# A change to a kernel

A Trainium2 kernel in Tile for eight cores. Each change is traced through the code before it is run; then its result is given, and at the end why.

## The kernel

This version passes the check below.

~~~python
import concourse.bass as bass
import concourse.tile as tile
from concourse import mybir
from concourse.masks import make_identity
BF = mybir.dt.bfloat16
F32 = mybir.dt.float32
F32R = mybir.dt.float32r
ALU = mybir.AluOpType
ACT = mybir.ActivationFunctionType
AX = mybir.AxisListType
ET = mybir.EngineType
RG = [list(range(8))]
EPS = 1e-5
BANKS = 8
W2_AT = (6500, 10000)
WS2_AT = 10600
WS_AT = 8000
W13_AT = (14500, 20000)
LAG_B = 7
NE = 16
INTER = 176
SH = 352
SHP = 384
HALF = 8 * INTER
def input_shard_spec():
    c8 = ("core_a", "core_b", "hbm")
    return {"x": (c8, None, None), "ctx_2048": (c8, None, None)}
def kernel(tc, ins, outs):
    nc = tc.nc
    W = {k.replace("L0_", ""): v for k, v in ins.items()}
    order = {ET.PE, ET.Activation, ET.DVE, ET.Pool, ET.SP}
    with tc.tile_pool(name="c", bufs=1) as cp, tc.tile_pool(name="w", bufs=2) as wp, tc.tile_pool(
        name="m", bufs=6
    ) as mp, tc.tile_pool(name="ps", bufs=BANKS, space=bass.MemoryType.PSUM) as pp, tc.manual_schedule(engines=order):
        body(nc, tc, W, outs[0], cp, wp, mp, pp)
class Plan:
    HOP = 200
    SAME = 130
    def __init__(self, banks):
        self.nodes, self.banks = [], banks
    def add(self, eng, dur, fn, deps=(), prio=0, take=0, at=0):
        n = dict(eng=eng, dur=dur, fn=fn, deps=list(deps), prio=prio, take=take, at=at, end=None, users=[])
        n["i"] = len(self.nodes)
        for d in n["deps"]:
            d["users"].append(n)
        self.nodes.append(n)
        return n
    def slot_time(self, live, take):
        need = sum(m["take"] for m in live) + take - self.banks
        if need <= 0:
            return 0, []
        done = sorted(
            (max(u["end"] for u in m["users"]), m["i"], m) for m in live if all(u["end"] is not None for u in m["users"])
        )
        out = []
        for end, _, m in done:
            out.append(m)
            need -= m["take"]
            if need <= 0:
                return end + self.HOP, out
        return None, out
    def run(self):
        free, order, live, todo = {}, [], [], list(self.nodes)
        while todo:
            ready = []
            for n in todo:
                if any(d["end"] is None for d in n["deps"]):
                    continue
                t = max(n["at"], free.get(n["eng"], 0))
                for d in n["deps"]:
                    gap = self.HOP if d["eng"] != n["eng"] else 0 if n["eng"] == "pe" else self.SAME
                    t = max(t, d["end"] + gap)
                if n["take"]:
                    ts, _ = self.slot_time(live, n["take"])
                    if ts is None:
                        continue
                    t = max(t, ts)
                ready.append(((t, n["prio"], n["i"]), n))
            assert ready, "no step can be placed"
            (t, _, _), n = min(
                (r for r in ready if not any(
                    m["eng"] == r[1]["eng"] and m["prio"] < r[1]["prio"] and k[0] < r[0][0] + r[1]["dur"]
                    for k, m in ready
                )),
                key=lambda r: r[0],
            )
            if n["take"]:
                for m in self.slot_time(live, n["take"])[1]:
                    live.remove(m)
                live.append(n)
            n["t"], n["end"] = t, t + n["dur"]
            free[n["eng"]] = n["end"]
            todo.remove(n)
            order.append(n)
        for n in sorted(order, key=lambda n: (n["t"], n["i"])):
            n["fn"]()
def body(nc, tc, W, out, cp, wp, mp, pp):
    v, s, g, pe = nc.vector, nc.scalar, nc.gpsimd, nc.tensor
    def ps(shape, dt, name):
        return pp.tile(shape, dt, name=name, tag="ps")
    xt = cp.tile([128, 2, 256], BF, name="xt")
    ct = cp.tile([128, 2, 256], BF, name="ct")
    nat = cp.tile([128, 3, 128], BF, name="nat")
    v.memset(nat[64:128], 0.0)
    thb = cp.tile([128, 1], BF, name="thb")
    v.memset(thb[64:128], 0.0)
    s.preload_act_table_set("natural_log_exp_and_others")
    nc.sync.dma_start(out=xt[:], in_=W["x"].rearrange("b p t -> p b t"))
    nc.sync.dma_start(out=nat[0:64, 1], in_=W["xattn_phi_w"][:, :])
    nc.sync.dma_start(out=ct[:], in_=W["ctx_2048"].rearrange("b p t -> p b t"))
    nc.sync.dma_start(out=nat[0:64, 0], in_=W["xattn_theta_w"][:, :])
    nc.sync.dma_start(out=nat[0:64, 2], in_=W["xattn_g_w"][:, :])
    ident = cp.tile([128, 128], BF, name="ident")
    make_identity(nc, ident[:])
    gb_bc = cp.tile([128, 64], BF, name="gb_bc")
    outb = cp.tile([128, 1], BF, name="outb")
    ow_n = cp.tile([128, 64], BF, name="ow_n")
    gam = cp.tile([64, 256], BF, name="gam")
    bet = cp.tile([64, 256], BF, name="bet")
    Wg_n = cp.tile([16, 256], BF, name="Wg_n")
    g.dma_start(out=thb[0:64], in_=W["xattn_theta_b"][:].unsqueeze(1))
    g.dma_start(out=gb_bc[:], in_=W["xattn_g_b"][:].unsqueeze(0).to_broadcast([128, 64]))
    g.dma_start(out=ow_n[:], in_=W["xattn_out_w"][:, :])
    g.dma_start(out=bet[:], in_=W["xattn_ln_beta"][:, :])
    g.dma_start(out=gam[:], in_=W["xattn_ln_gamma"][:, :])
    g.dma_start(out=outb[:], in_=W["xattn_out_b"][:].unsqueeze(1))
    g.dma_start(out=Wg_n[:], in_=W["ffn_Wg"][:, :])
    W2n = cp.tile([128, NE, 2, INTER], BF, name="W2n")
    Ws2n = cp.tile([128, 2, SH], BF, name="Ws2n")
    Ws1T = cp.tile([128, 2, SHP], BF, name="Ws1T")
    Ws3T = cp.tile([128, 2, SHP], BF, name="Ws3T")
    W1T = cp.tile([128, 2, NE * INTER], BF, name="W1T")
    W3T = cp.tile([128, 2, NE * INTER], BF, name="W3T")
    def load_w2(h):
        nc.sync.dma_start(
            out=W2n[:, 8 * h : 8 * h + 8].rearrange("p e r i -> p e (r i)"),
            in_=W["ffn_W2"].rearrange("e (p r) i -> p e (r i)", r=2)[:, 8 * h : 8 * h + 8],
        )
    def load_w13(h):
        for t, n in ((W1T, "ffn_W1"), (W3T, "ffn_W3")):
            nc.sync.dma_start_transpose(
                out=t[:, :, h * HALF : (h + 1) * HALF],
                in_=W[n].rearrange("e i d -> (e i) d")[h * HALF : (h + 1) * HALF, :],
            )
    load_w2(0)
    for t, n in ((Ws1T, "ffn_Ws1"), (Ws3T, "ffn_Ws3")):
        v.memset(t[:, :, SH:SHP], 0.0)
        nc.sync.dma_start_transpose(out=t[:, :, 0:SH], in_=W[n][:, :])
    load_w2(1)
    nc.sync.dma_start(
        out=Ws2n[:].rearrange("p r i -> p (r i)"), in_=W["ffn_Ws2"].rearrange("(p r) i -> p (r i)", r=2)
    )
    load_w13(0)
    load_w13(1)
    epsb = cp.tile([128, 1], F32, name="epsb")
    v.memset(epsb[:], EPS)
    avg = cp.tile([128, 128], F32, name="avg")
    v.memset(avg[:], 1.0 / 128.0)
    gm8 = [cp.tile([128, 8], F32, name=f"gm8_{b}") for b in range(2)]
    gx = [cp.tile([128, 2, 66], F32R, name=f"gx{b}") for b in range(2)]
    for b in range(2):
        v.memset(gm8[b][:], -1.0)
        v.memset(gx[b][:, :, 64:66].bitcast(F32), 1.0)
    identf = cp.tile([128, 128], F32, name="identf")
    v.tensor_copy(identf[:], ident[:])
    xc = cp.tile([128, 2, 256], F32, name="xc")
    g.tensor_tensor(out=xc[:], in0=xt[:], in1=ct[:], op=ALU.add)
    g.tensor_scalar(out=xc[:], in0=xc[:], scalar1=outb[:], scalar2=None, op0=ALU.add)
    P = Plan(BANKS)
    T = {}
    def sb(name, shape, dt):
        T[name] = cp.tile(shape, dt, name=name)
        return T[name]
    W2T = cp.tile([128, 22, 256], BF, name="W2T")
    Ws2T = cp.tile([128, 3, 256], BF, name="Ws2T")
    W2r = cp.tile([128, 2, NE, INTER], BF, name="W2r")
    w2_ready = {}
    def chunk(key, srcs, dst, n, at, deps, prio):
        def f():
            T[key] = ps([128, 2, 2, 128], BF, "w2p")
            for jj, pair in enumerate(srcs):
                for r in range(2):
                    pe.transpose(T[key][0:n, jj, r], pair[r], ident[:])
        def e():
            s.copy(dst.rearrange("i j (p r) -> i j r p", r=2), T[key][0:n, 0 : len(srcs)])
        a = P.add("pe", 107 * 2 * len(srcs), f, deps, prio, take=1, at=at)
        w2_ready[key] = P.add("act", 478 if len(srcs) == 2 else 264, e, [a], prio)
    for h in range(2):
        relay = []
        for q in (2 * h, 2 * h + 1):
            def f(q=q):
                v.tensor_copy(
                    W2r[:, :, 4 * q : 4 * q + 4].rearrange("p r e i -> p e r i"), W2n[:, 4 * q : 4 * q + 4]
                )
            relay.append(P.add("dve", 435, f, prio=40, at=W2_AT[h]))
        for j0 in range(0, 11, 2):
            srcs = [
                [W2r[:, r, 8 * h : 8 * h + 8].rearrange("p e i -> p (e i)")[:, j : HALF : 11] for r in range(2)]
                for j in range(j0, min(j0 + 2, 11))
            ]
            chunk(("r", h, j0), srcs, W2T[:, 11 * h + j0 : 11 * h + j0 + len(srcs)], 128, W2_AT[h], relay, 50)
    for j0, nj, n in ((0, 2, 128), (2, 1, 96)):
        srcs = [[Ws2n[:, r, 128 * j : 128 * j + n] for r in range(2)] for j in range(j0, j0 + nj)]
        chunk(("s", j0), srcs, Ws2T[0:n, j0 : j0 + nj], n, WS2_AT, [], 50)
    thT = cp.tile([128, 128], BF, name="thT")
    phT = cp.tile([128, 128], F32R, name="phT")
    gT = cp.tile([128, 64], F32R, name="gT")
    owT = cp.tile([64, 128], F32R, name="owT")
    WgT = cp.tile([128, 2, NE], F32R, name="WgT")
    thbp = cp.tile([128, 1], F32, name="thbp")
    nbet = cp.tile([64, 256], F32, name="nbet")
    betr = cp.tile([64, 256], F32R, name="betr")
    def small(key, fpe, shape, fact, at, prio, eng="act"):
        def f():
            T[key] = ps(shape, BF, key)
            fpe(T[key])
        a = P.add("pe", 107, f, [], prio, take=1, at=at)
        return P.add(eng, 158, lambda: fact(T[key]), [a], prio)
    w_ph = small(
        "wph", lambda t: pe.transpose(t[:], nat[:, 1], ident[:]), [128, 128], lambda t: s.copy(phT[:], t[:]), 3300, 1
    )
    w_th = small(
        "wth", lambda t: pe.transpose(t[:], nat[:, 0], ident[:]), [128, 128], lambda t: v.tensor_copy(thT[:], t[:]),
        3700, 2, "dve",
    )
    w_g = small(
        "wg", lambda t: pe.transpose(t[:], nat[:, 2], ident[:]), [128, 128], lambda t: s.copy(gT[:], t[:, 0:64]),
        4000, 3,
    )
    w_ow = small(
        "wow", lambda t: pe.transpose(t[:], ow_n[:], ident[:]), [64, 128], lambda t: s.copy(owT[:], t[:]), 5000, 30
    )
    def fwg(t):
        for k in range(2):
            pe.transpose(t[:, k], Wg_n[:, 128 * k : 128 * k + 128], ident[0:16, 0:16])
    w_wg = small("wwg", fwg, [128, 2, NE], lambda t: s.copy(WgT[:], t[:]), 7500, 30)
    w_thb = P.add("dve", 70, lambda: v.tensor_copy(thbp[:], thb[:]), at=3500, prio=2)
    w_nb = P.add(
        "dve", 200, lambda: v.tensor_scalar(out=nbet[:], in0=bet[:], scalar1=-1.0, scalar2=None, op0=ALU.mult),
        at=6500, prio=30,
    )
    w_br = P.add("dve", 200, lambda: v.tensor_copy(betr[:], bet[:]), at=6500, prio=30)
    def batch(b):
        pr = [10, 20][b]
        d = {}
        def t(name, shape, dt):
            d[name] = cp.tile(shape, dt, name=f"{name}{b}")
            return d[name]
        def p(name, shape, dt=F32):
            d[name] = ps(shape, dt, name)
            return d[name]
        def add(eng, dur, fn, deps, **kw):
            return P.add(eng, dur, fn, deps, kw.pop("prio", pr), **kw)
        def rstd(key, src, deps, scale=1.0):
            def f1():
                t(key + "l", [128, 1], F32)
                s.activation(out=d[key + "l"][:], in_=src(), func=ACT.Ln, bias=epsb[:], scale=scale)
            def f2():
                t(key, [128, 1], F32)
                s.activation(out=d[key][:], in_=d[key + "l"][:], func=ACT.Exp, scale=-0.5)
            return add("act", 94, f2, [add("act", 188, f1, deps)])
        def f():
            t("st1", [128, 6], F32)
            v.bn_stats(out=d["st1"][:], in_=xt[:, b])
        n = add("dve", 335, f, [], at=2300)
        def f():
            t("mv1", [128, 2], F32)
            v.bn_aggr(out=d["mv1"][:], in_=d["st1"][:])
        n = add("dve", 75, f, [n])
        n = rstd("r1", lambda: d["mv1"][:, 1:2], [n])
        def f():
            t("xn", [128, 256], F32R)
            v.tensor_scalar(
                out=d["xn"][:], in0=xt[:, b], scalar1=d["mv1"][:, 0:1], scalar2=d["r1"][:], op0=ALU.subtract,
                op1=ALU.mult,
            )
        xn = add("dve", 323, f, [n])
        def f():
            pe.matmul(p("thp", [128, 256])[:], thT[:], ct[:, b], start=True, stop=True)
        n = add("pe", 213, f, [w_th], take=1, at=3000)
        def f():
            s.activation(out=t("th", [128, 256], F32R)[:], in_=d["thp"][:], func=ACT.Identity, bias=thbp[:])
        th = add("act", 358, f, [n, w_thb])
        def f():
            pe.matmul(p("php", [128, 256])[:], phT[:], d["xn"][:], start=True, stop=True)
        n = add("pe", 373, f, [xn, w_ph], take=1)
        ph = add("dve", 331, lambda: v.tensor_copy(t("ph", [128, 256], F32R)[:], d["php"][:]), [n])
        def f():
            p("gp", [128, 2, 64])
            for k in range(2):
                pe.matmul(d["gp"][:, k], d["xn"][:, k * 128 : k * 128 + 128], gT[:], start=True, stop=True)
        n = add("pe", 426, f, [xn, w_g], take=1, prio=pr + 1)
        def f():
            v.tensor_tensor(
                out=gx[b][:, :, 0:64], in0=d["gp"][:], in1=gb_bc[:].unsqueeze(1).to_broadcast([128, 2, 64]),
                op=ALU.add,
            )
        gxn = add("dve", 202, f, [n], prio=pr + 1)
        def f():
            p("sc", [128, 2, 256])
            for k in range(2):
                pe.matmul(d["sc"][:, k], d["th"][:, k * 128 : k * 128 + 128], d["ph"][:], start=True, stop=True)
        n = add("pe", 540, f, [th, ph], take=1)
        def f():
            v.tensor_reduce(out=t("negm", [128, 2], BF)[:], in_=d["sc"][:], axis=AX.X, op=ALU.max, negate=True)
        ng = add("dve", 598, f, [n])
        def f():
            p("sT", [128, 2, 256])
            for k in range(2):
                pe.matmul(
                    d["sT"][:, k], d["ph"][:, k * 128 : k * 128 + 128], d["th"][:], start=(k == 0), stop=False,
                    skip_group_check=True,
                )
        st = add("pe", 426, f, [th, ph], take=1, prio=pr + 1)
        def f():
            for k in range(2):
                for j in range(2):
                    pe.matmul(
                        d["sT"][:, k, j * 128 : j * 128 + 128],
                        d["negm"][:, j : j + 1].to_broadcast([128, 128]),
                        ident[:],
                        start=False,
                        stop=(k == 1 and j == 1),
                        skip_group_check=True,
                    )
        n = add("pe", 428, f, [st, ng])
        n = add(
            "act", 478,
            lambda: s.activation(out=t("ex", [128, 2, 256], F32R)[:], in_=d["sT"][:], func=ACT.Exp), [n, st],
        )
        def f():
            p("tp", [128, 2, 66])
            for j in range(2):
                for k in range(2):
                    pe.matmul(
                        d["tp"][:, j], d["ex"][:, k, j * 128 : j * 128 + 128], gx[b][:, k], start=(k == 0),
                        stop=(k == 1),
                    )
        tp = add("pe", 853, f, [n, gxn], take=1)
        n = add("dve", 77, lambda: v.reciprocal(t("ri", [128, 2], F32)[:], d["tp"][:, :, 64]), [tp])
        def f():
            v.tensor_tensor(
                out=t("tx", [128, 2, 64], F32)[:], in0=d["tp"][:, :, 0:64],
                in1=d["ri"][:].unsqueeze(2).to_broadcast([128, 2, 64]), op=ALU.mult,
            )
        tx = add("dve", 202, f, [n, tp])
        def f():
            p("hp", [64, 256])
            for j in range(2):
                pe.transpose(d["hp"][:, j * 128 : j * 128 + 128], d["tx"][:, j], identf[:])
        hp = add("pe", 530, f, [tx], take=1)
        n = add(
            "dve", 202,
            lambda: v.bn_stats(out=t("st", [128, 6], F32)[:], in_=d["tx"][:].rearrange("p a l -> p (a l)")), [tx],
        )
        n = add("dve", 75, lambda: v.bn_aggr(out=t("mv", [128, 2], F32)[:], in_=d["st"][:]), [n])
        def f():
            mv = d["mv"]
            v.scalar_tensor_tensor(
                out=mv[:, 1:2], in0=mv[:, 0:1], scalar=mv[:, 0:1], in1=mv[:, 1:2], op0=ALU.mult, op1=ALU.add
            )
        n = add("dve", 130, f, [n])
        mvn = add(
            "pe", 426, lambda: pe.matmul(p("mvp", [128, 2])[:], avg[:], d["mv"][:], start=True, stop=True), [n], take=1
        )
        me = add("dve", 67, lambda: v.tensor_copy(t("me", [128, 2], F32)[:], d["mvp"][:]), [mvn])
        def f():
            v.scalar_tensor_tensor(
                out=t("nv", [128, 1], F32)[:], in0=d["me"][:, 0:1], scalar=d["me"][:, 0:1], in1=d["me"][:, 1:2],
                op0=ALU.mult, op1=ALU.subtract,
            )
        n = add("dve", 130, f, [me])
        rs = rstd("rs", lambda: d["nv"][:], [n], scale=-1.0)
        def f():
            v.scalar_tensor_tensor(
                out=t("ha", [64, 256], F32)[:], in0=d["hp"][:], scalar=d["me"][0:64, 0:1], in1=gam[:],
                op0=ALU.subtract, op1=ALU.mult,
            )
        ha = add("dve", 396, f, [me, hp], prio=pr + 1)
        def f():
            v.scalar_tensor_tensor(
                out=t("hr", [64, 256], F32R)[:], in0=d["ha"][:], scalar=d["rs"][0:64], in1=nbet[:], op0=ALU.mult,
                op1=ALU.max,
            )
        hr = add("dve", 396, f, [ha, rs, w_nb])
        wb = add(
            "pe", 373, lambda: pe.matmul(p("wt", [128, 256])[:], owT[:], betr[:], start=True, stop=False),
            [w_br, w_ow, ha], take=1, prio=pr + 2,
        )
        n = add("pe", 373, lambda: pe.matmul(d["wt"][:], owT[:], d["hr"][:], start=False, stop=True), [hr, wb])
        def f():
            v.tensor_tensor(out=t("x1", [128, 256], F32)[:], in0=d["wt"][:], in1=xc[:, b], op=ALU.add)
        x1 = add("dve", 335, f, [n, wb])
        n = add("dve", 335, lambda: v.bn_stats(out=t("st2", [128, 6], F32)[:], in_=d["x1"][:]), [x1])
        n = add("dve", 75, lambda: v.bn_aggr(out=t("mv2", [128, 2], F32)[:], in_=d["st2"][:]), [n])
        n = rstd("r2", lambda: d["mv2"][:, 1:2], [n])
        def f():
            v.tensor_scalar(
                out=t("n2", [128, 256], F32)[:], in0=d["x1"][:], scalar1=d["mv2"][:, 0:1], scalar2=d["r2"][:],
                op0=ALU.subtract, op1=ALU.mult,
            )
        n = add("dve", 323, f, [n])
        def f():
            p("np", [128, 2, 128])
            for k in range(2):
                pe.transpose(d["np"][:, k], d["n2"][:, k * 128 : k * 128 + 128], identf[:])
        n = add("pe", 530, f, [n], take=1)
        nr = add("act", 264, lambda: s.copy(t("nr", [128, 2, 128], F32R)[:], d["np"][:]), [n])
        nb = add("dve", 331, lambda: v.tensor_copy(t("nb", [128, 2, 128], BF)[:], d["np"][:]), [n])
        def f():
            p("lg", [128, NE])
            for k in range(2):
                pe.matmul(d["lg"][:], d["nr"][:, k], WgT[:, k], start=(k == 0), stop=(k == 1))
        lg = add("pe", 426, f, [nr, w_wg], take=1)
        n = add(
            "dve", 81,
            lambda: v.tensor_reduce(out=t("nm", [128, 1], F32)[:], in_=d["lg"][:], axis=AX.X, op=ALU.max, negate=True),
            [lg],
        )
        def f():
            t("e", [128, NE], F32)
            t("se", [128, 1], F32)
            s.activation(out=d["e"][:], in_=d["lg"][:], func=ACT.Exp, bias=d["nm"][:], accum_out=d["se"][:])
        e = add("act", 251, f, [n, lg])
        g8 = gm8[b]
        def f():
            v.tensor_reduce(out=g8[:, 0:4], in_=d["e"][:].rearrange("p (g m) -> p g m", g=4), axis=AX.X, op=ALU.max)
        n = add("dve", 85, f, [e])
        n = add("dve", 77, lambda: v.max(out=t("gt", [128, 8], F32)[:], in_=g8[:]), [n])
        def f():
            v.scalar_tensor_tensor(
                out=t("mk", [128, 4, 4], F32)[:],
                in0=g8[:, 0:4].unsqueeze(2).to_broadcast([128, 4, 4]),
                scalar=d["gt"][:, 1:2],
                in1=d["e"][:].rearrange("p (g m) -> p g m", g=4),
                op0=ALU.is_ge,
                op1=ALU.mult,
            )
        n = add("dve", 146, f, [n])
        rse = add("dve", 75, lambda: v.reciprocal(t("rse", [128, 1], F32)[:], d["se"][:]), [e], prio=pr + 1)
        n = add(
            "dve", 85, lambda: v.max(out=t("t8", [128, 8], F32)[:], in_=d["mk"][:].rearrange("p g m -> p (g m)")), [n]
        )
        def f():
            mk2 = d["mk"][:].rearrange("p g m -> p (g m)")
            v.scalar_tensor_tensor(
                out=t("c0", [128, NE], F32)[:], in0=mk2, scalar=d["t8"][:, 3:4], in1=mk2, op0=ALU.is_ge, op1=ALU.mult
            )
        n = add("dve", 146, f, [n])
        def f():
            v.tensor_scalar(
                out=t("c1", [128, NE, 16], BF)[:], in0=d["c0"][:].unsqueeze(2).to_broadcast([128, NE, 16]),
                scalar1=d["rse"][:], scalar2=None, op0=ALU.mult,
            )
        n = add("dve", 263, f, [n, rse])
        def f():
            p("cb", [128, 2, 128])
            for h in range(2):
                pe.matmul(
                    d["cb"][:, h], d["c1"][:, 8 * h : 8 * h + 8].rearrange("p e q -> p (e q)"), ident[:], start=True,
                    stop=True,
                )
        n = add("pe", 214, f, [n], take=1)
        cw = add("dve", 331, lambda: v.tensor_copy(t("cw", [128, 2, 128], BF)[:], d["cb"][:]), [n])
        return d, nb, e, cw
    B = [batch(b) for b in range(2)]
    silu_set = P.add("act", 1283, lambda: s.preload_act_table_set("silu_and_others"), [B[0][2], B[1][2]], 5)
    def lhs1(wt, k, tl):
        kind, i = tl
        if kind == "s":
            return wt[:, k, 128 * i : 128 * i + 128]
        h, j = divmod(i, 11)
        return wt[:, k, h * HALF + j : (h + 1) * HALF : 11]
    gs = [("s", 0), ("s", 1), ("s", 2)]
    gr = [[("r", 11 * h + a + q) for q in range(n)] for h in range(2) for a, n in ((0, 4), (4, 4), (8, 3))]
    gate = cp.tile([128, 2], BF, name="gate")
    every = [cp.tile([128, 8, 256], BF, name=f"every{b}") for b in range(2)]
    link = {}
    COL = 0.54
    def unit(b, gi, grp, prio):
        d, nb, _, cw = B[b]
        n = len(grp)
        u = {}
        def f():
            u["p1"] = ps([128, 4, 128], F32, "p1")
            u["p3"] = ps([128, 4, 128], F32, "p3")
            for key, wa, wb in (("p1", W1T, Ws1T), ("p3", W3T, Ws3T)):
                for q, tl in enumerate(grp):
                    for k in range(2):
                        pe.matmul(
                            u[key][:, q], lhs1(wb if tl[0] == "s" else wa, k, tl), d["nb"][:, k], start=(k == 0),
                            stop=(k == 1),
                        )
        if grp[0][0] == "s":
            at = WS_AT
        else:
            at = W13_AT[grp[0][1] // 11]
        l1 = P.add("pe", int(n * 512 * COL), f, [nb], prio, take=2, at=at)
        def f():
            u["sl"] = mp.tile([128, 4, 128], BF, name="sl")
            s.activation(out=u["sl"][:, 0:n], in_=u["p1"][:, 0:n], func=ACT.Silu)
        a = P.add("act", 110 + 92 * n, f, [l1, silu_set], prio)
        def f():
            u["hm"] = mp.tile([128, 4, 128], BF, name="hm")
            v.tensor_tensor(out=u["hm"][:, 0:n], in0=u["sl"][:, 0:n], in1=u["p3"][:, 0:n], op=ALU.mult)
        a = P.add("dve", 70 + 133 * n, f, [a, l1], prio)
        if grp[0][0] == "r":
            half = grp[0][1] // 11
            def f():
                u["hw"] = mp.tile([128, 4, 128], BF, name="hw")
                v.tensor_tensor(
                    out=u["hw"][:, 0:n],
                    in0=u["hm"][:, 0:n],
                    in1=d["cw"][:, half].unsqueeze(1).to_broadcast([128, n, 128]),
                    op=ALU.mult,
                )
            a = P.add("dve", 70 + 67 * n, f, [a, cw], prio)
            w2 = [w2_ready["r", i // 11, i % 11 // 2 * 2] for _, i in grp]
        else:
            w2 = [w2_ready["s", 0], w2_ready["s", 2]]
        def f():
            hw = u["hw"] if grp[0][0] == "r" else u["hm"]
            if gi == 0:
                d["y"], d["n"] = ps([128, 256], F32, "y"), 0
            for q, (kind, i) in enumerate(grp):
                if kind == "s":
                    kk = 96 if i == 2 else 128
                    l, r = hw[0:kk, q], Ws2T[0:kk, i]
                else:
                    l, r = hw[:, q], W2T[:, i]
                pe.matmul(d["y"][:], l, r, start=(d["n"] == 0), stop=(d["n"] == 24))
                d["n"] += 1
        deps = [a] + w2 + ([u0[b]] if gi else [])
        l2 = P.add("pe", int(n * 256 * COL), f, deps, prio - 0.5, take=0 if gi else 1)
        if gi == 0:
            u0[b] = l2
        return l1, l2, u
    u0 = {}
    seqs = [[gs] + gr, gr + [gs]]
    last = []
    for b in range(2):
        for gi, grp in enumerate(seqs[b]):
            l1, l2, u = unit(b, gi, grp, 60 + 2 * gi + (0 if b == 0 else LAG_B))
            if b == 0 and gi == 4:
                def f(u=u):
                    v.tensor_copy(gate[:], u["p3"][:, 0, 0:2])
                    for t in every:
                        v.tensor_copy(t[:, 0, 0:2], gate[:])
                    link["cc"] = tc.collective(
                        replica_groups=RG, shared_outs=[t[:] for t in every], sems=2,
                    )
                    link["c"] = link["cc"].__enter__()
                ready = P.add("dve", 200, f, [l1], 55)
        last.append(l2)
    for b in range(2):
        d = B[b][0]
        def f(b=b, d=d):
            d["o"] = cp.tile([128, 256], BF, name=f"o{b}")
            v.tensor_tensor(out=d["o"][:], in0=d["y"][:], in1=d["x1"][:], op=ALU.add)
            c = link["c"]
            d["inc"] = c.remote_dma_broadcast_einops(
                every[b][:], d["o"][:], remote_sem=c.sems[b], repeat="R p f -> S p R f"
            )
        a = P.add("dve", 335, f, [last[b], u0[b], ready], 4)
        def f(b=b, d=d):
            c = link["c"]
            c.wait_inc(c.sems[b], d["inc"], acquire=[every[b][:]])
            nc.sync.dma_start(out=out.rearrange("(r two) p d -> two p r d", two=2)[b], in_=every[b][:])
        P.add("sp", 500, f, [a], 4)
    P.run()
    link["cc"].__exit__(None, None, None)
~~~

## The check

Each version is built for the chip and then run in the instruction-level simulator with its race detector on. The run must end, and the outputs must be finite and agree with the reference within bounds. A version can fail by a data race, a semaphore race, a deadlock, NaN or inf, wrong values, a read of memory that it has not written, or a refusal by the build. The simulator fills memory that was never written with NaN and refuses most reads of bytes that still belong to an earlier tile. Tile gives a tile its slot at its first write; tiles of one tag take their slots in the order in which the code first writes them, while other ready work may be reordered; a deadlock over slots is found when the kernel is built. The race detector takes semaphore waits and drains, with what follows from them, as order. Queue order serves between TensorE's matmuls and transposes, except in the row-tile case below; on another engine it does not order a compute instruction's write after an earlier compute instruction's read, whatever the distance. It also counts as data races, when nothing orders them, two engines on one PSUM bank and 32-partition quadrant, reads included; two matmuls from different row tiles of one tiling mode into one bank and quadrant; and two Pool instructions in which different Q7 cores both read or both write the same 16 partitions, the cores being counted from each operand's start partition. A wait on an engine's compute instruction covers its earlier compute instructions. Most reads of SBUF or PSUM bytes last written under another tensor's name are refused, padding included.

## Change 1, to the kernel above

~~~diff
--- before.py
+++ after.py
@@ -1,3 +1,4 @@
+import math
 import concourse.bass as bass
 import concourse.tile as tile
 from concourse import mybir
@@ -36,6 +37,7 @@
 class Plan:
     HOP = 200
     SAME = 130
+    SLACK = 150
     def __init__(self, banks):
         self.nodes, self.banks = [], banks
     def add(self, eng, dur, fn, deps=(), prio=0, take=0, at=0):
@@ -79,7 +81,7 @@
             assert ready, "no step can be placed"
             (t, _, _), n = min(
                 (r for r in ready if not any(
-                    m["eng"] == r[1]["eng"] and m["prio"] < r[1]["prio"] and k[0] < r[0][0] + r[1]["dur"]
+                    m["eng"] == r[1]["eng"] and m["prio"] < r[1]["prio"] and k[0] + self.SLACK < r[0][0] + r[1]["dur"]
                     for k, m in ready
                 )),
                 key=lambda r: r[0],
@@ -105,8 +107,9 @@
     thb = cp.tile([128, 1], BF, name="thb")
     v.memset(thb[64:128], 0.0)
     s.preload_act_table_set("natural_log_exp_and_others")
-    nc.sync.dma_start(out=xt[:], in_=W["x"].rearrange("b p t -> p b t"))
+    nc.sync.dma_start(out=xt[:, 0], in_=W["x"][0])
     nc.sync.dma_start(out=nat[0:64, 1], in_=W["xattn_phi_w"][:, :])
+    nc.sync.dma_start(out=xt[:, 1], in_=W["x"][1])
     nc.sync.dma_start(out=ct[:], in_=W["ctx_2048"].rearrange("b p t -> p b t"))
     nc.sync.dma_start(out=nat[0:64, 0], in_=W["xattn_theta_w"][:, :])
     nc.sync.dma_start(out=nat[0:64, 2], in_=W["xattn_g_w"][:, :])
@@ -154,8 +157,12 @@
     load_w13(1)
     epsb = cp.tile([128, 1], F32, name="epsb")
     v.memset(epsb[:], EPS)
-    avg = cp.tile([128, 128], F32, name="avg")
-    v.memset(avg[:], 1.0 / 128.0)
+    avg = cp.tile([128, 128], F32R, name="avg")
+    v.memset(avg[:].bitcast(F32), 1.0 / 16384.0)
+    ebase = cp.tile([128, NE], F32, name="ebase")
+    v.memset(ebase[:], math.e)
+    mhalf = cp.tile([128, 1], F32, name="mhalf")
+    v.memset(mhalf[:], -0.5)
     gm8 = [cp.tile([128, 8], F32, name=f"gm8_{b}") for b in range(2)]
     gx = [cp.tile([128, 2, 66], F32R, name=f"gx{b}") for b in range(2)]
     for b in range(2):
@@ -262,7 +269,7 @@
         def f():
             t("st1", [128, 6], F32)
             v.bn_stats(out=d["st1"][:], in_=xt[:, b])
-        n = add("dve", 335, f, [], at=2300)
+        n = add("dve", 335, f, [], at=(2120, 2700)[b])
         def f():
             t("mv1", [128, 2], F32)
             v.bn_aggr(out=d["mv1"][:], in_=d["st1"][:])
@@ -296,74 +303,87 @@
                 op=ALU.add,
             )
         gxn = add("dve", 202, f, [n], prio=pr + 1)
-        def f():
-            p("sc", [128, 2, 256])
-            for k in range(2):
-                pe.matmul(d["sc"][:, k], d["th"][:, k * 128 : k * 128 + 128], d["ph"][:], start=True, stop=True)
-        n = add("pe", 540, f, [th, ph], take=1)
-        def f():
-            v.tensor_reduce(out=t("negm", [128, 2], BF)[:], in_=d["sc"][:], axis=AX.X, op=ALU.max, negate=True)
-        ng = add("dve", 598, f, [n])
-        def f():
-            p("sT", [128, 2, 256])
-            for k in range(2):
+        t("negm", [128, 2], BF)
+        ng = []
+        for j in range(2):
+            def f(j=j):
+                p(f"sc{j}", [128, 256])
+                pe.matmul(d[f"sc{j}"][:], d["th"][:, j * 128 : j * 128 + 128], d["ph"][:], start=True, stop=True)
+            n = add("pe", 320 if j == 0 else 213, f, [th, ph], take=1)
+            def f(j=j):
+                v.tensor_reduce(
+                    out=d["negm"][:, j : j + 1], in_=d[f"sc{j}"][:], axis=AX.X, op=ALU.max, negate=True
+                )
+            ng.append(add("dve", 335, f, [n]))
+        t("ex", [128, 2, 256], F32R)
+        ex = []
+        for k in range(2):
+            def f(k=k):
+                p(f"sT{k}", [128, 256])
                 pe.matmul(
-                    d["sT"][:, k], d["ph"][:, k * 128 : k * 128 + 128], d["th"][:], start=(k == 0), stop=False,
+                    d[f"sT{k}"][:], d["ph"][:, k * 128 : k * 128 + 128], d["th"][:], start=True, stop=False,
                     skip_group_check=True,
                 )
-        st = add("pe", 426, f, [th, ph], take=1, prio=pr + 1)
-        def f():
-            for k in range(2):
-                for j in range(2):
+            st = add("pe", 213, f, [th, ph], take=1, prio=pr + 1)
+            ms = []
+            for j in range(2):
+                def f(k=k, j=j):
                     pe.matmul(
-                        d["sT"][:, k, j * 128 : j * 128 + 128],
+                        d[f"sT{k}"][:, j * 128 : j * 128 + 128],
                         d["negm"][:, j : j + 1].to_broadcast([128, 128]),
                         ident[:],
                         start=False,
-                        stop=(k == 1 and j == 1),
+                        stop=(j == 1),
                         skip_group_check=True,
                     )
-        n = add("pe", 428, f, [st, ng])
-        n = add(
-            "act", 478,
-            lambda: s.activation(out=t("ex", [128, 2, 256], F32R)[:], in_=d["sT"][:], func=ACT.Exp), [n, st],
-        )
-        def f():
-            p("tp", [128, 2, 66])
+                ms.append(add("pe", 107, f, [st, ng[j]]))
+            def f(k=k):
+                s.activation(out=d["ex"][:, k], in_=d[f"sT{k}"][:], func=ACT.Exp)
+            ex.append(add("act", 265, f, ms + [st]))
+        tps = []
+        for k in range(2):
             for j in range(2):
-                for k in range(2):
+                def f(k=k, j=j):
+                    if (k, j) == (0, 0):
+                        p("tp", [128, 2, 66])
                     pe.matmul(
                         d["tp"][:, j], d["ex"][:, k, j * 128 : j * 128 + 128], gx[b][:, k], start=(k == 0),
-                        stop=(k == 1),
+                        stop=(k == 1), skip_group_check=True,
                     )
-        tp = add("pe", 853, f, [n, gxn], take=1)
-        n = add("dve", 77, lambda: v.reciprocal(t("ri", [128, 2], F32)[:], d["tp"][:, :, 64]), [tp])
+                tps.append(add("pe", 213, f, [ex[k], gxn] + tps[:1], take=0 if tps else 1))
+        n = add("dve", 77, lambda: v.reciprocal(t("ri", [128, 2], F32)[:], d["tp"][:, :, 64]), tps)
         def f():
             v.tensor_tensor(
                 out=t("tx", [128, 2, 64], F32)[:], in0=d["tp"][:, :, 0:64],
                 in1=d["ri"][:].unsqueeze(2).to_broadcast([128, 2, 64]), op=ALU.mult,
             )
-        tx = add("dve", 202, f, [n, tp])
-        def f():
-            p("hp", [64, 256])
-            for j in range(2):
+        tx = add("dve", 202, f, [n] + tps)
+        hps = []
+        for j in range(2):
+            def f(j=j):
+                if j == 0:
+                    p("hp", [64, 256])
                 pe.transpose(d["hp"][:, j * 128 : j * 128 + 128], d["tx"][:, j], identf[:])
-        hp = add("pe", 530, f, [tx], take=1)
-        n = add(
+            hps.append(add("pe", 265, f, [tx] + hps, take=1 - j, prio=pr + 2))
+        t("mv", [128, 2], F32R)
+        n1 = add(
             "dve", 202,
-            lambda: v.bn_stats(out=t("st", [128, 6], F32)[:], in_=d["tx"][:].rearrange("p a l -> p (a l)")), [tx],
+            lambda: v.tensor_reduce(
+                out=d["mv"][:, 0:1], in_=d["tx"][:].rearrange("p a l -> p (a l)"), axis=AX.X, op=ALU.add
+            ), [tx],
         )
-        n = add("dve", 75, lambda: v.bn_aggr(out=t("mv", [128, 2], F32)[:], in_=d["st"][:]), [n])
-        def f():
-            mv = d["mv"]
-            v.scalar_tensor_tensor(
-                out=mv[:, 1:2], in0=mv[:, 0:1], scalar=mv[:, 0:1], in1=mv[:, 1:2], op0=ALU.mult, op1=ALU.add
-            )
-        n = add("dve", 130, f, [n])
-        mvn = add(
-            "pe", 426, lambda: pe.matmul(p("mvp", [128, 2])[:], avg[:], d["mv"][:], start=True, stop=True), [n], take=1
-        )
-        me = add("dve", 67, lambda: v.tensor_copy(t("me", [128, 2], F32)[:], d["mvp"][:]), [mvn])
+        def f():
+            s.activation(
+                out=t("sq", [128, 128], BF)[:], in_=d["tx"][:].rearrange("p a l -> p (a l)"), func=ACT.Square,
+                accum_out=d["mv"][:, 1:2],
+            )
+        n2 = add("act", 250, f, [tx])
+        def f():
+            pe.matmul(p("mvp", [128, 2])[:], avg[:], d["mv"][:], start=True, stop=True)
+        mvn = add("pe", 213, f, [n1, n2], take=1)
+        def f():
+            v.tensor_copy(t("me", [128, 2], F32)[:], d["mvp"][:])
+        me = add("dve", 67, f, [mvn])
         def f():
             v.scalar_tensor_tensor(
                 out=t("nv", [128, 1], F32)[:], in0=d["me"][:, 0:1], scalar=d["me"][:, 0:1], in1=d["me"][:, 1:2],
@@ -376,52 +396,86 @@
                 out=t("ha", [64, 256], F32)[:], in0=d["hp"][:], scalar=d["me"][0:64, 0:1], in1=gam[:],
                 op0=ALU.subtract, op1=ALU.mult,
             )
-        ha = add("dve", 396, f, [me, hp], prio=pr + 1)
-        def f():
-            v.scalar_tensor_tensor(
-                out=t("hr", [64, 256], F32R)[:], in0=d["ha"][:], scalar=d["rs"][0:64], in1=nbet[:], op0=ALU.mult,
-                op1=ALU.max,
-            )
-        hr = add("dve", 396, f, [ha, rs, w_nb])
+        ha = add("dve", 396, f, [me] + hps, prio=pr + 1)
         wb = add(
-            "pe", 373, lambda: pe.matmul(p("wt", [128, 256])[:], owT[:], betr[:], start=True, stop=False),
-            [w_br, w_ow, ha], take=1, prio=pr + 2,
+            "pe", 373,
+            lambda: pe.matmul(
+                p("wt", [128, 256])[:], owT[:], betr[:], start=True, stop=False, skip_group_check=True
+            ),
+            [w_br, w_ow, mvn], take=1, prio=pr + 2,
         )
-        n = add("pe", 373, lambda: pe.matmul(d["wt"][:], owT[:], d["hr"][:], start=False, stop=True), [hr, wb])
-        def f():
-            v.tensor_tensor(out=t("x1", [128, 256], F32)[:], in0=d["wt"][:], in1=xc[:, b], op=ALU.add)
-        x1 = add("dve", 335, f, [n, wb])
-        n = add("dve", 335, lambda: v.bn_stats(out=t("st2", [128, 6], F32)[:], in_=d["x1"][:]), [x1])
-        n = add("dve", 75, lambda: v.bn_aggr(out=t("mv2", [128, 2], F32)[:], in_=d["st2"][:]), [n])
-        n = rstd("r2", lambda: d["mv2"][:, 1:2], [n])
+        t("hr", [64, 256], F32R)
+        t("x1", [128, 256], F32)
+        t("st2", [128, 2, 6], F32)
+        bns = []
+        for j in range(2):
+            sl = slice(128 * j, 128 * j + 128)
+            def f(sl=sl):
+                v.scalar_tensor_tensor(
+                    out=d["hr"][:, sl], in0=d["ha"][:, sl], scalar=d["rs"][0:64], in1=nbet[:, sl], op0=ALU.mult,
+                    op1=ALU.max,
+                )
+            n = add("dve", 263, f, [ha, rs, w_nb])
+            def f(sl=sl, j=j):
+                pe.matmul(
+                    d["wt"][:, sl], owT[:], d["hr"][:, sl], start=False, stop=True, skip_group_check=True
+                )
+            n = add("pe", 213, f, [n, wb])
+            def f(sl=sl):
+                v.tensor_tensor(out=d["x1"][:, sl], in0=d["wt"][:, sl], in1=xc[:, b, sl], op=ALU.add)
+            x1 = add("dve", 200, f, [n, wb])
+            bns.append(add("dve", 200, lambda sl=sl, j=j: v.bn_stats(out=d["st2"][:, j], in_=d["x1"][:, sl]), [x1]))
+        n = add("dve", 75, lambda: v.bn_aggr(out=t("mv2", [128, 2], F32)[:], in_=d["st2"][:]), bns)
+        if b == 0:
+            r2 = rstd("r2", lambda: d["mv2"][:, 1:2], [n])
+        else:
+            def f():
+                g.tensor_scalar(
+                    out=t("r2v", [128, 1], F32)[:], in0=d["mv2"][:, 1:2], scalar1=EPS, scalar2=None, op0=ALU.add
+                )
+                g.tensor_tensor(out=t("r2", [128, 1], F32)[:], in0=d["r2v"][:], in1=mhalf[:], op=ALU.pow)
+            r2 = add("pool", 800, f, [n])
         def f():
             v.tensor_scalar(
                 out=t("n2", [128, 256], F32)[:], in0=d["x1"][:], scalar1=d["mv2"][:, 0:1], scalar2=d["r2"][:],
                 op0=ALU.subtract, op1=ALU.mult,
             )
-        n = add("dve", 323, f, [n])
-        def f():
-            p("np", [128, 2, 128])
-            for k in range(2):
+        n2 = add("dve", 323, f, [r2])
+        t("nb", [128, 2, 128], BF)
+        t("nr", [128, 2, 128], F32R)
+        nps, nbs, nrs = [], [], []
+        for k in range(2):
+            def f(k=k):
+                if k == 0:
+                    p("np", [128, 2, 128])
                 pe.transpose(d["np"][:, k], d["n2"][:, k * 128 : k * 128 + 128], identf[:])
-        n = add("pe", 530, f, [n], take=1)
-        nr = add("act", 264, lambda: s.copy(t("nr", [128, 2, 128], F32R)[:], d["np"][:]), [n])
-        nb = add("dve", 331, lambda: v.tensor_copy(t("nb", [128, 2, 128], BF)[:], d["np"][:]), [n])
+            nps.append(add("pe", 265, f, [n2] + nps, take=1 - k))
+            nbs.append(add("dve", 200, lambda k=k: v.tensor_copy(d["nb"][:, k], d["np"][:, k]), [nps[k], nps[0]]))
+            nrs.append(
+                add("act", 160, lambda k=k: s.copy(d["nr"][:, k], d["np"][:, k]), [nps[k], nps[0]], prio=pr + 3)
+            )
         def f():
             p("lg", [128, NE])
             for k in range(2):
                 pe.matmul(d["lg"][:], d["nr"][:, k], WgT[:, k], start=(k == 0), stop=(k == 1))
-        lg = add("pe", 426, f, [nr, w_wg], take=1)
+        lg = add("pe", 426, f, nrs + [w_wg], take=1, prio=pr + 3)
         n = add(
             "dve", 81,
             lambda: v.tensor_reduce(out=t("nm", [128, 1], F32)[:], in_=d["lg"][:], axis=AX.X, op=ALU.max, negate=True),
             [lg],
         )
         def f():
-            t("e", [128, NE], F32)
-            t("se", [128, 1], F32)
-            s.activation(out=d["e"][:], in_=d["lg"][:], func=ACT.Exp, bias=d["nm"][:], accum_out=d["se"][:])
-        e = add("act", 251, f, [n, lg])
+            v.tensor_scalar(
+                out=t("z", [128, NE], F32)[:], in0=d["lg"][:], scalar1=d["nm"][:], scalar2=None, op0=ALU.add
+            )
+        n = add("dve", 81, f, [n, lg])
+        def f():
+            g.tensor_tensor(out=t("e", [128, NE], F32)[:], in0=ebase[:], in1=d["z"][:], op=ALU.pow)
+        e = add("pool", 3100, f, [n])
+        se = add(
+            "dve", 81, lambda: v.tensor_reduce(out=t("se", [128, 1], F32)[:], in_=d["e"][:], axis=AX.X, op=ALU.add),
+            [e], prio=pr + 4,
+        )
         g8 = gm8[b]
         def f():
             v.tensor_reduce(out=g8[:, 0:4], in_=d["e"][:].rearrange("p (g m) -> p g m", g=4), axis=AX.X, op=ALU.max)
@@ -437,7 +491,7 @@
                 op1=ALU.mult,
             )
         n = add("dve", 146, f, [n])
-        rse = add("dve", 75, lambda: v.reciprocal(t("rse", [128, 1], F32)[:], d["se"][:]), [e], prio=pr + 1)
+        rse = add("dve", 75, lambda: v.reciprocal(t("rse", [128, 1], F32)[:], d["se"][:]), [se], prio=pr + 4)
         n = add(
             "dve", 85, lambda: v.max(out=t("t8", [128, 8], F32)[:], in_=d["mk"][:].rearrange("p g m -> p (g m)")), [n]
         )
@@ -462,9 +516,9 @@
                 )
         n = add("pe", 214, f, [n], take=1)
         cw = add("dve", 331, lambda: v.tensor_copy(t("cw", [128, 2, 128], BF)[:], d["cb"][:]), [n])
-        return d, nb, e, cw
+        return d, nbs, [rs, r2], cw
     B = [batch(b) for b in range(2)]
-    silu_set = P.add("act", 1283, lambda: s.preload_act_table_set("silu_and_others"), [B[0][2], B[1][2]], 5)
+    silu_set = P.add("act", 1283, lambda: s.preload_act_table_set("silu_and_others"), B[0][2] + B[1][2], 5)
     def lhs1(wt, k, tl):
         kind, i = tl
         if kind == "s":
@@ -495,7 +549,7 @@
             at = WS_AT
         else:
             at = W13_AT[grp[0][1] // 11]
-        l1 = P.add("pe", int(n * 512 * COL), f, [nb], prio, take=2, at=at)
+        l1 = P.add("pe", int(n * 512 * COL), f, nb, prio, take=2, at=at)
         def f():
             u["sl"] = mp.tile([128, 4, 128], BF, name="sl")
             s.activation(out=u["sl"][:, 0:n], in_=u["p1"][:, 0:n], func=ACT.Silu)
~~~

### Trace

1. The hunks in order.
   - `SLACK` loosens the planner's priority filter.
   - The `x` load splits into `xt[:, 0]` and `xt[:, 1]`.
   - `avg` becomes F32R with 1/16384; `ebase` and `mhalf` are new SBUF tiles.
   - `bn_stats` start times change per batch.
   - `sc` and `sT` split into `sc0`, `sc1`, `sT0`, `sT1`, one bank each under tag `ps`.
   - `negm` and `ex` are written in halves.
   - `tp` matmuls become four nodes, k outer and j inner, in one bank.
   - `hp` splits by j. `mv` becomes a sum (DVE) plus a sum of squares (ACT `accum_out`).
   - `hr`, `wt`, `x1`, `st2` split into column halves.
   - `r2` of batch 1 and `e` move to Pool `pow`.
   - `np`, `nb`, `nr` split by k.
   - `se`, `rse`, the returned tuple, `silu_set` and the deps of `l1` follow.

2. Planner. Can the new filter leave no candidate? A ready node is dropped only for one of lower `prio` on its engine. The lowest-`prio` ready node on each engine is never dropped, so `min` always has an element.

3. Loads and constants. The two `xt` loads cover `b` = 0 and 1, and `W["x"][0]` is [128, 256] like `xt[:, 0]`. `avg` is filled through `.bitcast(F32)`, as `gx` is. `ebase` and `mhalf` are memset in full before use. Growth is under 1 KiB per partition for these.

4. Scores. `sc0` holds query half 0 against all 256 keys, and its max goes to `negm[:, 0:1]`; `sc1` goes to column 1. Each has its own bank, and its taking node has the reduce as user, so the slot release is counted. `sT0` gets `start=True` over all 256 columns, then two `start=False` matmuls on columns 0:128 and 128:256. Their bits are set by the first, so both add. `sT1` does the same in another bank. `ms` depends on `st` and `ng[j]`. This part holds.

5. Attention product. The lines are:
   `for k in range(2): for j in range(2):` with `pe.matmul(d["tp"][:, j], ..., start=(k == 0), stop=(k == 1), skip_group_check=True)`.
   `tp` is [128, 2, 66] fp32, 528 bytes, so both j halves lie in one 2 KiB bank and across the same four quadrants. The accumulation for j = 0 is now open while j = 1 starts. Does the second start disturb the first?

6. First the order on the PE. Node (0,0) has no tp dep; the other three depend on it through `tps[:1]`. (0,1) needs `ex[0]`, already satisfied, so its time is the end of (0,0) with gap 0. (1,0) also needs `ex[1]`, an ACT step of 265 placed after `ex[0]`, plus `HOP` 200. With `ex[0]` ending at time E and `gxn` early, (0,0) starts at E+200 at the earliest, (0,1) at E+413, and (1,0) cannot start before E+465. If `gxn` is late and all are ready together, the three have equal time and `prio`, and the key falls to `n["i"]`, where (0,1) was added before (1,0). Within a tp group the order is therefore (0,0), (0,1), (1,0), (1,1). `run()` calls `fn` in time order, and the PE stream keeps that order.

7. Now the bits, with real columns. The Trainium skill's PSUM page states that a matmul with `first_mm` clears the bits over the whole 2 KiB bank in the quadrants written, not only over its output columns.
   - (0,0), start: clears the bank's bits, writes columns 0–65, sets their bits.
   - (0,1), start: clears the bank's bits again, columns 0–65 included, writes columns 66–131, sets only those.
   - (1,0), no start: columns 0–65 have clear bits, so it overwrites. The k = 0 sum is lost.
   - (1,1), no start: columns 66–131 have set bits, so it adds. This half is right.

8. Could the clearing be narrower in the simulator that runs this? The kernel before the change has `start=(k == 0)` in `sT`, where k = 1 writes other columns of the bank without start. That is right on reused banks only if the k = 0 start cleared those columns too. The old `tp` loop ran j outer, so j = 0 was complete before the start of j = 1; data stays when bits are cleared. The new order loses that, and `skip_group_check=True` removes the group check's objection.

9. What reaches the output? For j = 0, both the 64 value columns and column 64, the denominator, hold only keys 128–255. The reciprocal is of a positive sum, so the result is finite: a softmax over half the keys for half the queries. `tx`, `mv`, `hp` and the norm over all of `tx` carry it at full scale, since the norm divides by the spread. It then passes through `wt`, `x1`, the router and the experts, in both batches. The size of `gam` and the exact bounds are not printed, but a changed context average for 128 of 256 positions is not rounding.

10. Statistics. The sum over 128 columns and 128 partitions is 16384 elements, matching 1/16384. `nv` is mean² − E[x²], and `scale=-1.0` turns it into the variance. The builder's view of a DVE add reduction and an ACT `accum_out` into F32R is not printed: elements are 4 bytes wide, but a low-precision refusal cannot be excluded from the lines.

11. `wt` halves. `wb` starts over all 256 columns; both j matmuls are `start=False` on set bits, so both add. `x1` half 0 reads on DVE while PE may write half 1 of the same bank. Both touch one tile, and Tile serializes a same-bank pair of two engines within a tensor. `wb` lists both matmuls and both `x1` nodes as users.

12. `np`, `hp`. The transposes accumulate nothing, so a later clear harms no data. `nbs` and `nrs` list `nps[0]`, so the slot is held until they end. DVE and ACT reads of that bank get the same serialization as in step 11.

13. Pool. `r2v`, `r2`, `e`, `ebase`, `z` and `mv2` are all in SBUF; `lg` is read from PSUM by DVE, not by Pool. `r2` reads the same partitions that `r2v` wrote, so each core reads its own. e^z with z ≤ 0 is finite, and `mv2` + EPS is positive.

14. Table sets. `Square` runs before `rs`, and `silu_set` waits on `rs` and `r2` of both batches, after every Exp and Ln on ACT. The later ACT `s.copy` is filler in every set. `nb` is passed as a list to `P.add`, which takes a list.

15. Weighing. The lost k = 0 partial sum in `tp` occurs on every schedule the planner can give, in both batches, with finite results. An F32R refusal in step 10 would come earlier but is only possible. The forecast is a run that ends with finite outputs that miss the reference.

Verdict before the run: it gives wrong values (chance of passing: 5 in 100).

### Result

The version was refused by the build.

~~~text
ValueError: Not accumulating in float32! This might be a precision bug. Fix or silence `with nc.allow_low_precision(reason=...):`
~~~

## Trying a fix

Step 10 suspected this: the refusal "Not accumulating in float32!" fits the add reduction into F32R `mv`; the ACT `accum_out` column shares it. Sums need an F32 tile, then a rounding copy for the F32R matmul. Steps 5 to 8 also found the `tp` start, which clears its neighbour's bits.

~~~diff
--- before.py
+++ after.py
@@ -348,5 +348,5 @@
                         p("tp", [128, 2, 66])
                     pe.matmul(
-                        d["tp"][:, j], d["ex"][:, k, j * 128 : j * 128 + 128], gx[b][:, k], start=(k == 0),
+                        d["tp"][:, j], d["ex"][:, k, j * 128 : j * 128 + 128], gx[b][:, k], start=(k == 0 and j == 0),
                         stop=(k == 1), skip_group_check=True,
                     )
@@ -366,9 +366,10 @@
                 pe.transpose(d["hp"][:, j * 128 : j * 128 + 128], d["tx"][:, j], identf[:])
             hps.append(add("pe", 265, f, [tx] + hps, take=1 - j, prio=pr + 2))
+        t("mvf", [128, 2], F32)
         t("mv", [128, 2], F32R)
         n1 = add(
             "dve", 202,
             lambda: v.tensor_reduce(
-                out=d["mv"][:, 0:1], in_=d["tx"][:].rearrange("p a l -> p (a l)"), axis=AX.X, op=ALU.add
+                out=d["mvf"][:, 0:1], in_=d["tx"][:].rearrange("p a l -> p (a l)"), axis=AX.X, op=ALU.add
             ), [tx],
         )
@@ -376,7 +377,8 @@
             s.activation(
                 out=t("sq", [128, 128], BF)[:], in_=d["tx"][:].rearrange("p a l -> p (a l)"), func=ACT.Square,
-                accum_out=d["mv"][:, 1:2],
+                accum_out=d["mvf"][:, 1:2],
             )
         n2 = add("act", 250, f, [tx])
+        n1 = add("dve", 67, lambda: v.tensor_copy(d["mv"][:], d["mvf"][:]), [n1, n2])
         def f():
             pe.matmul(p("mvp", [128, 2])[:], avg[:], d["mv"][:], start=True, stop=True)
~~~

Both sums now land in F32, and `tensor_copy` rounds them into the F32R operand after both producers. One start in `tp` clears the bank; (0,1) overwrites on clear bits, and both k = 1 matmuls add. The new tile costs 32 bytes per partition and batch. Remaining risks are a Pool `pow` restriction, the rounded variance, and a changed plan order. A pass is more likely than not. Chance of passing: 72 in 100.

The patched version passed the check.

The pass confirms that no accumulation left in the patched version is refused, and that its values agree. It does not show whether the reduction or the `accum_out` raised the message, nor what the `tp` line does alone, since all hunks ran together. The patch cures the fault and keeps the F32R matmul, at the price of a DVE copy that waits for both sums. It was not run on a chip.

## Why change 1 failed

The rule comes from the message: an add reduction or an ACT `accum_out` whose result is not float32 is refused unless it stands under `allow_low_precision`. Before the change `mv` was F32 and was filled by `bn_aggr`. `negm` was already a BF result of `tensor_reduce`, but with `ALU.max`, which adds nothing. In the patched version `sq` stays BF beside an F32 `accum_out` and passes, so that output was not at fault.

On a chip. The build refuses this version, so no program exists and nothing reaches a chip.

The trace in hindsight. Step 10 reached the right lines and left them open. The check counts a refusal by the build as a failure, and 4-byte width does not make F32R the dtype F32. A comparison of accumulating outputs would have singled these lines out: `se`, in the old `accum_out` and in the new reduce, is F32, and only the new `mv` columns are sums along the free dimension into another dtype.

Step 15 then ranked a fault that appears only in a run above one that stops the build.

The fault of steps 5 to 9 in `tp` was not run. By the PSUM page it stands. The patched version does not have it, since `start=(k == 0 and j == 0)` leaves one clear for the bank.

To carry over. When a change retypes the tile that receives an add reduction or an `accum_out`, compare its dtype with F32 and look for `allow_low_precision` around that instruction before weighing faults that need a run.
